# A change to a kernel

A Trainium2 kernel in raw Bass. Each change is traced through the code before it is run; then its result is given, and at the end why.

## The inputs

From the reference program:

~~~python
kernel_name = 'mk_decoder_postln_d4_seqx_r8_efa6a5'
~~~

The reference program's inputs, by name, type and shape:

~~~text
x: float32 [8, 256, 128]
ctx_1024: float32 [8, 64, 128]
mask_BxS2_ik0: int32 [8, 64]
mask_BxS2_bf1: bool [8, 64]
L0_attn_Wq: float32 [128, 128]
L0_attn_Wk: float32 [128, 128]
L0_attn_Wv: float32 [128, 128]
L0_attn_W_G: float32 [128, 128]
L0_attn_W_O: float32 [128, 128]
L0_xattn_Wq: float32 [128, 128]
L0_xattn_bq: float32 [128]
L0_xattn_Wk: float32 [128, 128]
L0_xattn_bk: float32 [128]
L0_xattn_Wv: float32 [128, 128]
L0_xattn_bv: float32 [128]
L0_xattn_Wo: float32 [128, 128]
L0_xattn_bo: float32 [128]
L0_ffn_Wr: float32 [128, 8]
L0_ffn_br: float32 [8]
L0_ffn_W1: float32 [8, 128, 512]
L0_ffn_b1: float32 [8, 512]
L0_ffn_W2: float32 [8, 512, 128]
L0_ffn_b2: float32 [8, 128]
L1_attn_Wq: float32 [128, 128]
L1_attn_bq: float32 [128]
L1_attn_Wk: float32 [128, 128]
L1_attn_bk: float32 [128]
L1_attn_Wv: float32 [128, 128]
L1_attn_bv: float32 [128]
L1_attn_W1: float32 [128, 128]
L1_attn_b1: float32 [128]
L1_attn_W2: float32 [512, 128]
L1_attn_b2: float32 [512]
L1_attn_W3: float32 [128, 512]
L1_attn_b3: float32 [128]
L1_xattn_key_matrix: float32 [128, 128]
L1_xattn_value_matrix: float32 [128, 128]
L1_ffn_Wr: float32 [128, 8]
L1_ffn_br: float32 [8]
L1_ffn_W1: float32 [8, 128, 256]
L1_ffn_b1: float32 [8, 256]
L1_ffn_W2: float32 [8, 256, 128]
L1_ffn_b2: float32 [8, 128]
L2_attn_Wq: float32 [128, 128]
L2_attn_Wk: float32 [128, 128]
L2_attn_Wv: float32 [128, 128]
L2_xattn_Wq: float32 [128, 128]
L2_xattn_bq: float32 [128]
L2_xattn_Wk: float32 [128, 128]
L2_xattn_bk: float32 [128]
L2_xattn_Wv: float32 [128, 128]
L2_xattn_bv: float32 [128]
L2_xattn_Wo: float32 [128, 128]
L2_xattn_bo: float32 [128]
L2_ffn_base_w: float32 [128, 128]
L2_ffn_base_b: float32 [128]
L2_ffn_gate_w: float32 [10, 128]
L2_ffn_lora_A: float32 [8, 16, 128]
L2_ffn_lora_B: float32 [8, 128, 16]
L3_attn_w_qkv: float32 [128, 3072]
L3_attn_w_out: float32 [1024, 128]
L3_attn_b_out: float32 [128]
L3_attn_ln_gamma: float32 [128]
L3_attn_ln_beta: float32 [128]
L3_xattn_Wq: float32 [128, 128]
L3_xattn_bq: float32 [128]
L3_xattn_Wk: float32 [128, 128]
L3_xattn_bk: float32 [128]
L3_xattn_Wv: float32 [128, 128]
L3_xattn_bv: float32 [128]
L3_xattn_Wo: float32 [128, 128]
L3_xattn_bo: float32 [128]
L3_ffn_weight: float32 [128, 128]
L3_ffn_gamma: float32 [128]
L3_ffn_beta: float32 [128]
~~~

## The kernel

This version passes the check below. Parts that the changes do not touch are left out, as marked.

~~~python
import numpy as np
import concourse.bass as bass
from concourse import mybir
from contextlib import ExitStack
ALU = mybir.AluOpType
ACT = mybir.ActivationFunctionType
AX = mybir.AxisListType
F32 = mybir.dt.float32
BF16 = mybir.dt.bfloat16
I32 = mybir.dt.int32
U32 = mybir.dt.uint32
U8 = mybir.dt.uint8
B, S, D, SK = 8, 256, 128, 64
P = 128
# ... lines 15 to 96 left out
    def made(self, name):
        k, _, count = self.place[name]
        return self.full[k], count
    def copied(self, name):
        k, _, count = self.place[name]
        return self.read_[k], count
class Own:
    def __init__(self, eng, step_sem, psum, sig):
        self.eng, self.step_sem, self.psum, self.sig = eng, step_sem, psum, sig
# ... lines 106 to 112 left out
    def flag(self, name):
        return self._next(self.sig(name), name)
    def read(self, product):
        self.last = self.psum.copied(product)
        return self.last[0]
    def own(self):
        return self.last
def decoder(nc, x, ctx_t, ctx_d, keep0, keep3, weights, bcols, rows, b2s, out):
    ctx = ExitStack()
    with ctx:
# ... lines 123 to 137 left out
        psum = Psum(ctx.enter_context(nc.psum_tensor("banks", [P, 8, CH], F32)), bank_full, bank_read)
# ... lines 139 to 258 left out
        V, A, G, PE = nc.vector, nc.scalar, nc.gpsimd, nc.tensor
# ... lines 260 to 306 left out
        def end_act(act, L, c):
            act.eng.wait_ge(*psum.made(f"{L}.xT{c}"))
            A.copy(XT[:, chunk(c)], psum.view(f"{L}.xT{c}")).then_inc(act.read(f"{L}.xT{c}"), 1)
        def add_bias_pool(pool, L, before, bias, chunks=range(NC)):
# ... lines 311 to 326 left out
        def move_act(act, product, dst):
            act.eng.wait_ge(*psum.made(product))
            v = psum.view(product)
            A.copy(dst, v).then_inc(act.read(product), 1)
# ... lines 331 to 335 left out
        class ret:
            a = Carve(False)
            QT, KT = a(T), a(T)
# ... lines 339 to 348 left out
        def retention_pe(pe):
# ... lines 350 to 364 left out
            def scores(k):
# ... lines 366 to 370 left out
                for hh in range(2):
                    key = ret.KM[:, k % 4, hh]
                    PE.matmul(v[:, hh, 0:256], key[:, 0:128], ret.QT[:, b * S:b * S + S], start=True, stop=True)
                    ins = PE.matmul(v[:, hh, 256:384], key[:, 128:256], ret.QT[:, b * S + 128:b * S + S],
                                    start=True, stop=True)
                ins.then_inc(psum.filled(f"ret.s{k}"), 1)
            def values(m):
# ... lines 378 to 383 left out
                for key_block in range(2):
                    for h in range(4):
# ... lines 386 to 391 left out
                        else:
                            ins = PE.matmul(v[32 * h:32 * h + 32, half * S + 128:half * S + S], values, sd[:, 256:384],
                                            start=False, stop=True, skip_group_check=True)
# ... lines 395 to 422 left out
        def retention_act(act):
            for c in range(NC):
                end_act(act, "in", c)
            for c in range(NC):
# ... lines 427 to 432 left out
                A.activation(ret.SG[:, ctiles(c)], ret.VG[:, ctiles(c), D:2 * D], ACT.Exp, scale=-1.0)\
# ... lines 434 to 516 left out
        class Cross:
# ... lines 518 to 645 left out
            def rounds_act(self, act, first, last):
                L = self.L
                self.exp_act(act, first)
                for t in range(first, last):
# ... lines 650 to 655 left out
                    A.copy(self.ET[:, (t // 2) % 2, :, t % 2], v).then_inc(act.read(f"{L}.eT{t}"), 1)
# ... lines 657 to 673 left out
            def exp_act(self, act, t):
                act.eng.wait_ge(*psum.copied(f"{self.L}.s{t}"))
                e = self.SS[:, t % 3]
                A.activation(e, e, ACT.Exp).then_inc(act.flag(self.L + ".exp"), 1)
# ... lines 678 to 723 left out
            def start_dve(self, dve):
# ... lines 725 to 734 left out
                kt = self.KT.rearrange("p b k -> p (b k)")
                if self.keep is not None:
                    V.scalar_tensor_tensor(kt, v[:, 0:NB * SK], bcol(self.p + "_bk"),
                                           self.keepf.rearrange("p b k -> p (b k)"), ALU.add, ALU.mult)\
                        .then_inc(dve.read(f"{L}.k"), 1)
                else:
                    V.tensor_scalar(kt, v[:, 0:NB * SK], bcol(self.p + "_bk"), None, ALU.add)\
# ... lines 742 to 812 left out
        class Moe:
# ... lines 814 to 925 left out
            def exp_act(self, act, c):
                act.eng.wait_ge(sig(self.L + ".shifted"), c + 1)
                A.activation(self.EL[:, ctiles(c)], self.EL[:, ctiles(c)], ACT.Exp).then_inc(act.flag(self.L + ".exp"), 1)
            def gates_act(self, act, c):
                act.eng.wait_ge(*psum.made(f"{self.L}.gT{c}"))
                v = psum.view(f"{self.L}.gT{c}")
                A.copy(self.GT[:, chunk(c)], v[0:8]).then_inc(act.read(f"{self.L}.gT{c}"), 1)
            def hidden_act(self, act, i):
                for j in range(self.J):
                    if self.act_share(j):
# ... lines 936 to 938 left out
                        A.activation(self.HT[:, i % 2, j], v, ACT.Relu,
# ... lines 940 to 1041 left out
        class cos:
            a = Carve(True)
            QKV = a(4, 3 * D)
            QT, KT = a(CH), a(CH)
# ... lines 1046 to 1053 left out
        def cosine_pe(pe, c, between=nothing):
# ... lines 1055 to 1084 left out
            for b in range(2):
                pe.wait_ge(*psum.copied(f"cos.pT{2 * c + b}"))
                for kt in range(2):
                    ins = PE.matmul(v[:, b * S:b * S + S], cos.QKV[:, 2 * b + kt, 2 * D:3 * D],
                                    cos.PT[:, b, kt, :], start=kt == 0, stop=kt == 1)
# ... lines 1090 to 1110 left out
        def turn_probs_pe(pe, name, src, local, b, ready, count):
            pe.wait_ge(sig(ready), count)
            v = psum.take(pe, f"{name}.pT{b}")
            for kt in range(2):
                for t in range(2):
                    ins = PE.transpose(v[:, kt * S + t * P:kt * S + t * P + P], src[:, 2 * local + t, tile(kt)], ident[:])
            ins.then_inc(psum.filled(f"{name}.pT{b}"), 1)
        def cosine_act(act, c, between=nothing):
            for t in range(4):
                act.eng.wait_ge(*psum.copied(f"cos.qkv{4 * c + t}"))
                for j in range(2):
                    act.eng.wait_ge(*act.own())
                    ins = A.activation(cos.sq, cos.QKV[:, t, j * D:j * D + D], ACT.Square,
# ... lines 1124 to 1132 left out
            for b in range(2):
# ... lines 1134 to 1136 left out
                for t in range(2):
                    i = 2 * b + t
                    ins = A.activation(cos.PR[:, i], v[:, t * S:t * S + S], ACT.Exp, bias=cos.nb[:, i:i + 1],
# ... lines 1140 to 1149 left out
            A.activation(cos.H1, psum.view(f"cos.h1{c}"), ACT.Relu, bias=bcol("L1_attn_b1"))\
                .then_inc(act.read(f"cos.h1{c}"), 1)
            between(4)
            for j in range(0, 4, 2):
                act.eng.wait_ge(*psum.made(f"cos.h2{c}.{j}"))
                A.activation(cos.H2[:, j], psum.view(f"cos.h2{c}.{j}"), ACT.Relu, bias=bcol("L1_attn_b2", j))\
# ... lines 1156 to 1210 left out
        class one:
            a = Carve(False)
            a(moe0.WORDS)
            KT = a(NB, SK)
# ... lines 1215 to 1249 left out
        def one_start_act(act):
            act.eng.wait_ge(*psum.made("one.k"))
            v = psum.view("one.k")
            A.copy(one.KT.rearrange("p b k -> p (b k)"), v[:, 0:NB * SK]).then_inc(act.read("one.k"), 1)
            act.eng.wait_ge(*psum.made("one.v"))
            v = psum.view("one.v")
            A.copy(one.VV.rearrange("p b k -> p (b k)"), v[0:64, 0:NB * D]).then_inc(act.read("one.v"), 1)
        def one_act(act, c, between=nothing):
# ... lines 1258 to 1260 left out
            for t in range(4):
                ins = A.activation(one.PR[:, t], v[:, t * SK:t * SK + SK], ACT.Exp, bias=one.mx[:, t:t + 1],
# ... lines 1263 to 1269 left out
            A.copy(one.PT, v[0:64]).then_inc(act.read(f"one.pT{c}"), 1)
# ... lines 1271 to 1295 left out
        class spm:
            a = Carve(False)
            QT, KT = a(T), a(T)
# ... lines 1299 to 1323 left out
        def sparse_values_pe(pe, c):
# ... lines 1325 to 1327 left out
            for b in (2 * c, 2 * c + 1):
                pe.wait_ge(*psum.copied(f"spm.pT{b}"))
                for t in range(2):
                    at = tile((b % 2) * 2 + t)
                    for kt in range(2):
                        ins = PE.matmul(v[:, at], spm.PT[:, b % 2, kt, tile(t)], spm.VV[:, 2 * b + kt, :],
                                        start=kt == 0, stop=kt == 1)
# ... lines 1335 to 1339 left out
        def sparse_shift_act(act, c):
            for b in (2 * c, 2 * c + 1):
# ... lines 1342 to 1344 left out
                for t in range(2):
                    i = 2 * b + t
                    ins = A.activation(spm.Z[:, i], v[:, t * S:t * S + S], ACT.Identity, bias=spm.mx[:, i:i + 1],
# ... lines 1348 to 1377 left out
        def sort_dve(dve, c, first, last):
            rows_of = lambda a, w: a.rearrange("p t (n w) -> p (t n) w", w=w)
            for j in range(first, last):
# ... lines 1381 to 1384 left out
                i, o = rows_of(src, w), rows_of((spm.SA, spm.SB)[j % 2], w)
# ... lines 1386 to 1542 left out
            for c in range(NC):
                x_t_ready(pe, "x2", c)
                for half in range(2):
                    v = psum.take(pe, f"lora.lz{c}{half}")
                    for t in range(2):
                        ins = PE.matmul(v[:, t * 138:t * 138 + 138], XT[:, tile(4 * c + 2 * half + t)],
                                        WS[:, w0:w0 + 138], start=True, stop=True)
                    ins.then_inc(psum.filled(f"lora.lz{c}{half}"), 1)
            for c in range(NC):
                pe.wait_ge(sig("lora.z"), c + 1)
                turn_pe(pe, "lora.z", lora.LZ[:, :, 10:138], c)
            for c in range(NC):
                pe.wait_ge(*psum.copied(f"lora.zT{c}"))
                v = psum.take(pe, f"lora.out{c}")
                for t in range(4):
                    PE.matmul(v[:, tile(t)], XT[:, tile(4 * c + t)], W("L2_ffn_base_w"), start=True, stop=False)
                    ins = PE.matmul(v[:, tile(t)], lora.ZT[:, tile(4 * c + t)], W("L2_ffn_lora_B"),
                                    start=False, stop=True)
                ins.then_inc(psum.filled(f"lora.out{c}"), 1)
            for c in range(NC):
                end_pe(pe, "lora", c)
        def lora_act(act):
            for c in range(NC):
                act.eng.wait_ge(sig("lora.shifted"), c + 1)
                A.activation(lora.EL[:, ctiles(c)], lora.EL[:, ctiles(c)], ACT.Exp).then_inc(act.flag("lora.exp"), 1)
            for c in range(NC):
                move_act(act, f"lora.zT{c}", lora.ZT[:, chunk(c)])
            for c in range(NC):
                end_act(act, "lora", c)
        def lora_dve(dve):
            for c in range(NC):
                for half in range(2):
                    dve.eng.wait_ge(*psum.made(f"lora.lz{c}{half}"))
                    v = psum.view(f"lora.lz{c}{half}")
                    t = 4 * c + 2 * half
                    V.tensor_copy(lora.LZ[:, t:t + 2], v[:, 0:276].rearrange("p (t n) -> p t n", t=2)).then_inc(dve.read(f"lora.lz{c}{half}"), 1)
                dve.eng.wait_ge(*dve.own())
                for t in range(4 * c, 4 * c + 4):
                    V.max(lora.M8[:, t], lora.LZ[:, t, 0:10]).then_inc(dve.step(), 1)
                dve.eng.wait_ge(*dve.own())
                for t in range(4 * c, 4 * c + 4):
                    V.max_index(lora.I8[:, t], lora.M8[:, t], lora.LZ[:, t, 0:10]).then_inc(dve.step(), 1)
                V.tensor_tensor(lora.EL[:, ctiles(c)], lora.LZ[:, ctiles(c), 0:8],
                                           bc(lora.M8[:, ctiles(c), 0], 2, 8), ALU.subtract).then_inc(dve.flag("lora.shifted"), 1)
                dve.eng.wait_ge(*dve.own())
                V.tensor_copy(lora.IF[:, ctiles(c)], lora.I8[:, ctiles(c)]).then_inc(dve.step(), 1)
            for c in range(NC):
                g, h2, ex = lora.G[:, ctiles(c)], lora.H2[:, ctiles(c)], bc(expert[:], 1, 4)
                dn, zr = lora.dn[:, ctiles(c)], lora.zr[:, ctiles(c)]
                dve.eng.wait_ge(*dve.own())
                V.tensor_tensor(g, ex, bc(lora.IF[:, ctiles(c), 0], 2, 8), ALU.is_equal).then_inc(dve.step(), 1)
                V.tensor_tensor(h2, ex, bc(lora.IF[:, ctiles(c), 1], 2, 8), ALU.is_equal).then_inc(dve.step(), 1)
                dve.eng.wait_ge(*dve.own())
                V.tensor_tensor(g, g, h2, ALU.add).then_inc(dve.step(), 1)
                dve.eng.wait_ge(*dve.own())
                dve.eng.wait_ge(sig("lora.exp"), c + 1)
                V.tensor_tensor(g, g, lora.EL[:, ctiles(c)], ALU.mult).then_inc(dve.step(), 1)
                dve.eng.wait_ge(*dve.own())
                V.tensor_reduce(dn, g, AX.X, ALU.add).then_inc(dve.step(), 1)
                dve.eng.wait_ge(*dve.own())
                V.tensor_scalar(zr, dn, 0.0, None, ALU.is_equal).then_inc(dve.step(), 1)
                dve.eng.wait_ge(*dve.own())
                V.tensor_tensor(dn, dn, zr, ALU.add).then_inc(dve.step(), 1)
                dve.eng.wait_ge(*dve.own())
                V.reciprocal(dn, dn).then_inc(dve.step(), 1)
                dve.eng.wait_ge(*dve.own())
                V.tensor_scalar(dn, dn, 32.0 / 16.0, None, ALU.mult).then_inc(dve.step(), 1)
                dve.eng.wait_ge(*dve.own())
                V.tensor_tensor(g, g, bc(dn, 2, 8), ALU.mult).then_inc(dve.step(), 1)
                dve.eng.wait_ge(*dve.own())
                for t in range(4 * c, 4 * c + 4):
                    z = lora.LZ[:, t, 10:138].rearrange("p (e r) -> p e r", e=8)
                    ins = V.tensor_tensor(z, z, bc(lora.G[:, t], 2, 16), ALU.mult)
                    if t % 4 < 3:
                        ins.then_inc(dve.step(), 1)
                ins.then_inc(dve.flag("lora.z"), 1)
            end_dve(dve, "lora", "lora.out", XB)
        def lora_pool(pool):
            add_bias_pool(pool, "lora", "x2", "L2_ffn_base_b")
            end_pool(pool, "lora")
# ... lines 1623 to 1629 stand in the diff
            HL = a(2, 2 * P, dt=BF16)
            E = a(2, 4, 2, S)
            ES = a(2, 4, S)
            rc = a(S)
            OT = a(2, 8, S)
            Y = XB
        def big_pe(pe):
            head = lambda h: slice(32 * h, 32 * h + 32)
            pe.wait_ge(w_loaded[6], 16)
            wq = W("L3_attn_w_qkv")
            def project(n):
                b, g = divmod(n, 8)
                if n % 16 == 0:
                    pe.wait_ge(*psum.copied(f"lora.xT{b // 2}"))
                v = psum.take(pe, f"big.qk{n}")
                PE.matmul(v[:, 0:S], wq[:, tile(g)], XT[:, b * S:b * S + S], start=True, stop=True)
                PE.matmul(v[:, S:2 * S], wq[:, 1024 + g * P:1024 + g * P + P], XT[:, b * S:b * S + S],
                          start=True, stop=True).then_inc(psum.filled(f"big.qk{n}"), 1)
                v = psum.take(pe, f"big.v{n}")
                for t in range(2):
                    ins = PE.matmul(v[:, tile(t)], XT[:, tile(2 * b + t)], wq[:, 2048 + g * P:2048 + g * P + P],
                                    start=True, stop=True)
                ins.then_inc(psum.filled(f"big.v{n}"), 1)
            def maxima(n):
                pe.wait_ge(sig("big.qk16"), n + 1)
                for pair in range(2):
                    v = psum.take(pe, f"big.m{n}.{pair}", 2)
                    for t in range(2):
                        for hh in range(2):
                            rows_of = head(2 * pair + hh)
                            ins = PE.matmul(v[:, hh, t * S:t * S + S], big.QK16[rows_of, n % 2, tile(t)],
                                            big.QK16[rows_of, n % 2, S:2 * S], start=True, stop=True)
                    ins.then_inc(psum.filled(f"big.m{n}.{pair}"), 1)
            def shifts(n):
                pe.wait_ge(sig("big.shift"), n + 1)
                v = psum.take(pe, f"big.hT{n}")
                for t in range(2):
                    ins = PE.transpose(v.bitcast(BF16)[:, tile(t)],
                                       shift_parts[:, n % 2, t].rearrange("p h w -> p (h w)"), ident16[:])
                ins.then_inc(psum.filled(f"big.hT{n}"), 1)
            def scores(n):
                pe.wait_ge(*psum.copied(f"big.hT{n}"))
                for pair in range(2):
                    v = psum.take(pe, f"big.e{n}.{pair}", 2)
                    for hh in range(2):
                        rows_of = head(2 * pair + hh)
                        PE.matmul(v[:, hh].rearrange("p (a q) -> p a q", a=2), ones16[rows_of, :],
                                  bc(big.HL[rows_of, n % 2], 1, 2), start=True, stop=True)
# ... lines 1678 to 1685 stand in the diff
                pe.wait_ge(*psum.copied(f"big.v{n}"))
                v = psum.take(pe, f"big.o{n}")
                for kt in range(2):
                    for h in range(4):
                        PE.matmul(v[32 * h:32 * h + 32, 0:S], big.VV[:, n % 4, kt, 32 * h:32 * h + 32],
                                  big.E[:, n % 2, h, kt, :], start=kt == 0, stop=kt == 1)
                for h in range(4):
                    ins = PE.matmul(v[32 * h:32 * h + 32, S:2 * S], ones32[:], big.ES[:, n % 2, h, :],
# ... lines 1694 to 1715 stand in the diff
        def big_output_pe(pe, b):
            pe.wait_ge(*psum.copied(f"big.o{8 * b + 7}"))
            v = psum.take(pe, f"big.out{b}")
            for t in range(2):
                for g in range(8):
                    ins = PE.matmul(v[:, tile(t)], big.OT[:, b % 2, g, tile(t)], W("L3_attn_w_out")[:, tile(g)],
                                    start=g == 0, stop=g == 7)
# ... lines 1723 to 1733 stand in the diff
                A.copy(big.VV[:, n % 4].rearrange("p a d -> p (a d)"),
                       psum.view(f"big.v{n}")[:, 0:2 * P]).then_inc(act.read(f"big.v{n}"), 1)
            def shift_copy(n):
                if n >= 2:
                    act.eng.wait_ge(*psum.made(f"big.e{n - 2}.1"))
# ... lines 1739 to 1750 stand in the diff
                    act.eng.wait_ge(*psum.made(f"big.e{n}.{pair}"))
# ... lines 1752 to 1767 stand in the diff
                for pair in range(2):
                    dve.eng.wait_ge(*psum.made(f"big.m{n}.{pair}"))
                    v = psum.view(f"big.m{n}.{pair}").rearrange("p h (t k) -> p h t k", t=2)
                    V.tensor_reduce(big.mx[:, 2 * pair:2 * pair + 2], v, AX.X, ALU.max,
                                    negate=True).then_inc(dve.read(f"big.m{n}.{pair}"), 1)
                if n >= 2:
                    dve.eng.wait_ge(*psum.made(f"big.hT{n - 2}"))
                dve.eng.wait_ge(*dve.own())
                V.tensor_copy(shift_parts[:, n % 2, :, :, 0], mx).then_inc(dve.step(), 1)
                dve.eng.wait_ge(*dve.own())
                V.tensor_tensor(shift_parts[:, n % 2, :, :, 1], mx, shift_parts[:, n % 2, :, :, 0],
                                ALU.subtract).then_inc(dve.flag("big.shift"), 1)
            def divide(n):
                b, g = divmod(n, 8)
                dve.eng.wait_ge(*dve.own())
                dve.eng.wait_ge(*psum.made(f"big.o{n}"))
                v = psum.view(f"big.o{n}")
# ... lines 1785 to 1802 stand in the diff
            dve.eng.wait_ge(*psum.made(f"big.out{b}"))
            v = psum.view(f"big.out{b}")[:, 0:2 * P].rearrange("p (t d) -> p t d", t=2)
            V.tensor_tensor(R[:, 2 * b:2 * b + 2], v, bc(row("L3_attn_b_out"), 1, 2),
                            ALU.add).then_inc(dve.read(f"big.out{b}"), 1)
        def big_norm_dve(dve, c, part):
            y, r = big.Y[:, ctiles(c)], R[:, ctiles(c)]
            if part == 0:
                norm_stats(dve, c, r, "bign", 1e-6)
            if part == 1:
                norm_apply(dve, c, r, y, "bign")
                dve.eng.wait_ge(*dve.own())
                V.tensor_tensor(y, y, bc(row("L3_attn_ln_gamma"), 1, 4), ALU.mult).then_inc(dve.step(), 1)
                dve.eng.wait_ge(*dve.own())
                V.tensor_tensor(y, y, bc(row("L3_attn_ln_beta"), 1, 4), ALU.add).then_inc(dve.step(), 1)
                dve.eng.wait_ge(*dve.own())
                V.tensor_tensor(r, y, X[:, ctiles(c)], ALU.add).then_inc(dve.step(), 1)
                end_sum_dve(dve, "big", c)
            if part == 2:
                end_norm_dve(dve, "big", c)
        def big_last_sum_dve(dve):
            big_bias_dve(dve, NB - 1)
            big_norm_dve(dve, 1, 0)
        def big_last_norm_dve(dve):
            big_norm_dve(dve, 1, 1)
            big_norm_dve(dve, 1, 2)
        def big_pool(pool):
            for n in range(GROUPS):
                if n >= 2:
                    pool.eng.wait_ge(*psum.made(f"big.o{n - 2}"))
                pool.eng.wait_ge(*psum.copied(f"big.e{n}.1"))
                G.tensor_tensor(big.ES[:, n % 2], big.E[:, n % 2, :, 0], big.E[:, n % 2, :, 1],
                                ALU.add).then_inc(pool.flag("big.sums"), 1)
                if n == 19:
                    norm_rstd(pool, 0, "bign")
                if n == 21:
                    norm_rstd(pool, 0, "big")
        def absmax_dve(dve, c):
            norm_stats(dve, c, X[:, ctiles(c)], "fin", EPS)
            V.tensor_copy(XALL[:, bass.ds(step * NT + 4 * c, 4), :], X[:, ctiles(c)]).then_inc(dve.step(), 1)
            y = R[:, ctiles(c)]
            normed_dve(dve, c, X[:, ctiles(c)], y, "fin")
            dve.eng.wait_ge(*dve.own())
            V.tensor_reduce(ABSMAX[:, bass.ds(step * NT + 4 * c, 4)], y, AX.X, ALU.max,
                            apply_absolute_value=True).then_inc(dve.step(), 1)
        def normed_dve(dve, c, src, y, name):
            norm_apply(dve, c, src, y, name)
            dve.eng.wait_ge(*dve.own())
            V.tensor_tensor(y, y, bc(row("L3_ffn_gamma"), 1, 4), ALU.mult).then_inc(dve.step(), 1)
            dve.eng.wait_ge(*dve.own())
            V.tensor_tensor(y, y, bc(row("L3_ffn_beta"), 1, 4), ALU.add).then_inc(dve.step(), 1)
        NCH = B // 2
        KEPT = NCH - NC
        class last:
            a = Carve(False)
            amax, scale, inv, f = a(1), a(1), a(1), a(1)
            wsum, wtot, delta, ndelta = a(1), a(1), a(1), a(1)
            tern, neg, aw = a(D), a(D), a(D)
            sums, tots = a(2), a(2)
            tern16 = a(D, dt=BF16)
            Q = a(2, 4, D)
            Q16 = a(NCH, 4, D, dt=BF16)
            QT = a(NCH, 4 * P, dt=BF16)
            RR = a(NCH, 4, D)
            OUT = a(NCH, 4, D)
        def last_ffn():
            ROUND = 1.5 * 2.0 ** 23
            RMAX, RADD = bass.bass_isa.ReduceOp.max, bass.bass_isa.ReduceOp.add
            psum.reset()
            with nc.Block(no_gpsimd_drain=True) as block:
                @block.tensor
                def _(pe):
                    for c in range(NCH):
                        pe.wait_ge(sig("last.q"), c + 1)
                        v = psum.take(pe, f"last.qT{c}").bitcast(BF16)
                        for t in range(4):
                            ins = PE.transpose(v[:, tile(t)], last.Q16[:, c, t], ident16[:])
                        ins.then_inc(psum.filled(f"last.qT{c}"), 1)
                    pe.wait_ge(sig("last.tern16"), 1)
                    for c in range(NCH):
                        pe.wait_ge(*psum.copied(f"last.qT{c}"))
                        v = psum.take(pe, f"last.y{c}")
                        for t in range(4):
# ... lines 1885 to 1955 left out
                def _(eng):
                    act = Own(eng, act_step, psum, sig)
                    for c in range(NCH):
                        eng.wait_ge(*psum.made(f"last.qT{c}"))
                        v = psum.view(f"last.qT{c}").bitcast(BF16)
                        A.copy(last.QT[:, c], v[:, 0:4 * P]).then_inc(act.read(f"last.qT{c}"), 1)
# ... lines 1962 to 2079 left out
~~~

## The check

Each version is built for the chip and then run in the instruction-level simulator with its race detector on. The run must end, and the outputs must be finite and agree with the reference within bounds. A version can fail by a data race, a semaphore race, a deadlock, NaN or inf, wrong values, a read of memory that it has not written, or a refusal by the build. The simulator fills memory that was never written with NaN and refuses most reads of bytes that still belong to an earlier tile. The race detector takes semaphore waits and drains, with what follows from them, as order. Queue order serves between TensorE's matmuls and transposes, except in the row-tile case below; on another engine it does not order a compute instruction's write after an earlier compute instruction's read, whatever the distance. It also counts as data races, when nothing orders them, two engines on one PSUM bank and 32-partition quadrant, reads included; two matmuls from different row tiles of one tiling mode into one bank and quadrant; and two Pool instructions in which different Q7 cores both read or both write the same 16 partitions, the cores being counted from each operand's start partition. A wait on an engine's compute instruction covers its earlier compute instructions. Most reads of SBUF or PSUM bytes last written under another tensor's name are refused, padding included.

## Change 1, to the kernel above

~~~diff
--- before.py
+++ after.py
@@ -1623,7 +1623,7 @@
         GROUPS = NB * 8
         class big:
             a = Carve(False)
-            QK = a(3, 2 * S)
+            QK = a(4, 2 * S)
             QK16 = a(2, 2 * S, dt=BF16)
             VV = a(4, 2, P)
             mx = a(4, 2)
@@ -1678,8 +1678,8 @@
                     for kt in range(2):
                         for hh in range(2):
                             rows_of = head(2 * pair + hh)
-                            ins = PE.matmul(v[:, hh, kt * S:kt * S + S], big.QK[rows_of, n % 3, S + kt * P:S + kt * P + P],
-                                            big.QK[rows_of, n % 3, 0:S], start=False, stop=True, skip_group_check=True)
+                            ins = PE.matmul(v[:, hh, kt * S:kt * S + S], big.QK[rows_of, n % 4, S + kt * P:S + kt * P + P],
+                                            big.QK[rows_of, n % 4, 0:S], start=False, stop=True, skip_group_check=True)
                     ins.then_inc(psum.filled(f"big.e{n}.{pair}"), 1)
             def values(n):
                 pe.wait_ge(sig("big.sums"), n + 1)
@@ -1694,22 +1694,23 @@
                                     start=True, stop=True)
                 ins.then_inc(psum.filled(f"big.o{n}"), 1)
             project(0)
+            maxima(0)
             project(1)
-            maxima(0)
+            project(2)
             shifts(0)
             for n in range(GROUPS + 1):
-                if n + 2 < GROUPS:
-                    project(n + 2)
                 if n + 1 < GROUPS:
                     maxima(n + 1)
                 if n < GROUPS:
                     scores(n)
-                if n + 1 < GROUPS:
-                    shifts(n + 1)
                 if n >= 1:
                     values(n - 1)
                 if n >= 9 and n % 8 == 1:
                     big_output_pe(pe, n // 8 - 1)
+                if n + 3 < GROUPS:
+                    project(n + 3)
+                if n + 1 < GROUPS:
+                    shifts(n + 1)
                 if n == 25:
                     end_pe(pe, "big", 0)
             big_output_pe(pe, NB - 1)
@@ -1723,11 +1724,14 @@
             ins.then_inc(psum.filled(f"big.out{b}"), 1)
         def big_act(act):
             def copies(n):
-                if n >= 3:
-                    act.eng.wait_ge(*psum.made(f"big.e{n - 3}.1"))
+                if n >= 4:
+                    act.eng.wait_ge(*psum.made(f"big.e{n - 4}.1"))
                 act.eng.wait_ge(*psum.made(f"big.qk{n}"))
                 v = psum.view(f"big.qk{n}")
-                A.copy(big.QK[:, n % 3], v).then_inc(act.read(f"big.qk{n}"), 1)
+                if n >= 2:
+                    act.eng.wait_ge(*psum.made(f"big.m{n - 2}.1"))
+                A.copy(big.QK16[:, n % 2], v).then_inc(act.flag("big.qk16"), 1)
+                A.copy(big.QK[:, n % 4], v).then_inc(act.read(f"big.qk{n}"), 1)
                 if n >= 4:
                     act.eng.wait_ge(*psum.made(f"big.o{n - 4}"))
                 act.eng.wait_ge(*psum.made(f"big.v{n}"))
@@ -1739,12 +1743,10 @@
                 act.eng.wait_ge(*psum.made(f"big.hT{n}"))
                 A.copy(big.HL[:, n % 2], psum.view(f"big.hT{n}").bitcast(BF16)[:, 0:2 * P])\
                     .then_inc(act.read(f"big.hT{n}"), 1)
-            copies(0)
-            copies(1)
+            for n in range(3):
+                copies(n)
             shift_copy(0)
             for n in range(GROUPS):
-                if n + 2 < GROUPS:
-                    copies(n + 2)
                 for pair in range(2):
                     if n >= 2:
                         act.eng.wait_ge(*psum.made(f"big.o{n - 2}"))
@@ -1752,16 +1754,13 @@
                     A.activation(big.E[:, n % 2, 2 * pair:2 * pair + 2].rearrange("p a b q -> p a (b q)"),
                                  psum.view(f"big.e{n}.{pair}"), ACT.Exp,
                                  scale=32 ** -0.5).then_inc(act.read(f"big.e{n}.{pair}"), 1)
+                if n + 3 < GROUPS:
+                    copies(n + 3)
                 if n + 1 < GROUPS:
                     shift_copy(n + 1)
                 if n == 25:
                     end_act(act, "big", 0)
         def big_dve(dve):
-            def halves(n):
-                if n >= 2:
-                    dve.eng.wait_ge(*psum.made(f"big.m{n - 2}.1"))
-                dve.eng.wait_ge(*psum.copied(f"big.qk{n}"))
-                V.tensor_copy(big.QK16[:, n % 2], big.QK[:, n % 3]).then_inc(dve.flag("big.qk16"), 1)
             def maxima(n):
                 mx = big.mx.rearrange("p h t -> p t h")
                 dve.eng.wait_ge(*dve.own())
@@ -1785,18 +1784,14 @@
                 V.reciprocal(big.rc, v[:, S:2 * S]).then_inc(dve.step(), 1)
                 dve.eng.wait_ge(*dve.own())
                 V.tensor_tensor(big.OT[:, b % 2, g], v[:, 0:S], big.rc, ALU.mult).then_inc(dve.read(f"big.o{n}"), 1)
-            halves(0)
-            halves(1)
             maxima(0)
             for n in range(GROUPS + 1):
+                if n + 1 < GROUPS:
+                    maxima(n + 1)
                 if n >= 10 and n % 8 == 2:
                     big_bias_dve(dve, n // 8 - 1)
                 if n in (19, 21, 23):
                     big_norm_dve(dve, 0, (n - 19) // 2)
-                if n + 1 < GROUPS:
-                    maxima(n + 1)
-                if n + 2 < GROUPS:
-                    halves(n + 2)
                 if n >= 1:
                     divide(n - 1)
         def big_bias_dve(dve, b):
~~~

### Trace

1. The diff, hunk by hunk.
- `QK = a(3, 2 * S)` becomes `a(4, 2 * S)`: 2 KiB more per partition, and later carves shift.
- `scores` indexes QK by `n % 4`.
- PE order becomes project 0, maxima 0, projects 1 and 2, shifts 0. Each trip is then maxima(n+1), scores(n), values(n-1), output, project(n+3), shifts(n+1), `end_pe`.
- ACT `copies` waits for e{n-4}.1, and also writes QK16 with flag `big.qk16`.
- ACT order: three copies first, then `copies(n + 3)` after the exps.
- DVE loses `halves`, and runs `maxima(n + 1)` ahead of `big_bias_dve`, the norms and `divide`.

2. QK ring. ACT writes `big.QK[:, n % 4]` after `psum.made(f"big.e{n - 4}.1")`. For n=4, slot 0 was read by scores(0). e0.1 is the later pair, and matmuls complete in program order (the Trainium skill, TensorE page), so both pairs are done. For n=31, slot 3 waits for e27.1. On the read side, `scores(n)` waits for `copied(big.hT{n})`. ACT increments that after copies(n) on its own queue, and a wait covers earlier instructions. The ring closes.

3. QK16 ring. The slot is `n % 2`, and the write waits for `made(big.m{n - 2}.1)`. For n=2 that is m0.1, and PE now issues maxima(0) before project(2), so it can be met. For n=31 it is m29.1. `maxima(n)` waits for `sig("big.qk16")` at n+1, and ACT makes one flag per copies, in order. DVE no longer flags this name in the printed code, so there is one writer. ACT may read PSUM and write BF16 to SBUF, so the operands are legal. Both copies read qk{n}, and the bank's release is on the later one. This closes.

4. Removed `halves` carried the DVE wait for `copied(big.qk{n})`. Does any DVE line still read QK? The printed `maxima` reads only the m banks and mx. Nothing is left uncovered. The first writes into shifted carve space follow project(0). PE reaches that after both `end_pe(pe, "lora", c)`, which depend on the end of the lora work. The growth is small.

5. Semaphore order between ACT and PE. ACT trip n runs copies(n+3), which needs e{n-1}.1, m{n+1}.1, o{n-1}, qk{n+3} and v{n+3}. PE trip n issues maxima(n+1), scores(n), values(n-1) and project(n+3) in that order, so all are issued by then. At n=0, copies(3) needs m1.1, qk3 and v3. At n=15, copies(18) needs e14.1, m16.1 and o14. At n=28, copies(31) needs e27.1, m29.1 and o27. By named waits alone there is no cycle.

6. Banks. The tensor has 8 banks, and `take` waits for the previous holder to be copied. Its body is left out. The names advance through 8 banks, and a two-bank take must be adjacent because `v[:, hh]` is one view. With banks handed out in rotation, a normal trip takes 4+4+1+2+1 = 12. maxima(n+1) lands on e(n-1), which ACT trip n-1 has read. scores(n) lands on o(n-2), qk(n+2), v(n+2) and hT(n). o(n-2) is read by DVE `divide` at trip n-1, and ACT has handled the others. values(n-1) lands on m(n+1).0, read by DVE at trip n. Normal trips run on.

7. Output trips. NB is 4, since `XT` is gated by `lora.xT{b // 2}` with two chunks and B is 8 over two steps (`NCH = B // 2`). GROUPS is then 32, and outputs fall at n = 9, 17 and 25. out{b} is read only by `big_bias_dve`, on DVE at n = 10, 18 and 26. The new DVE order at n=10 is `maxima(11)`, then bias(0). So out0's bank stays held until m11.0 and m11.1 are made. Does PE need that bank before m11.1? Let out0 be bank p. Then qk12, v12 and hT10 take p+1, p+2 and p+3, and m11 takes p+4 to p+7. With no skipped bank, p+8 is first wanted by e10.0, after m11.1. That case closes, by a margin of zero banks.

8. A skipped bank removes the margin. A pair cannot start at bank 7, so it moves to bank 0. If p=1: qk12=2, v12=3, hT10=4, m11.0=5,6, and m11.1 moves from 7 to 0,1. Bank 1 is out0. PE waits for out0 to be copied, and DVE waits for `made(big.m11.1)` before it reads out0. The same happens at p=3: hT10=6, m11.0=0,1, m11.1=2,3. For p=5 or 7 there is no collision at this trip. The starting bank of this phase is not printed.

9. Trip 25 adds another take. After output 2 come project(28), shifts(26), then `if n == 25: end_pe(pe, "big", 0)`, which must fill big.xT0, since `end_act` reads `psum.view(f"{L}.xT{c}")`. From out2 at p: qk28=p+1, v28=p+2, hT26=p+3, xT0=p+4, m27.0=p+5,p+6, m27.1=p+7,p+8. p+8 is out2's own bank even with no skip, and a skip brings the bank no later than this same maxima. PE's take for m27.1 therefore waits for `dve.read("big.out2")`.

10. DVE at n=26: `maxima(n + 1)` is maxima(27), whose second pass runs `dve.eng.wait_ge(*psum.made("big.m27.1"))`. Only after that does `big_bias_dve(dve, 2)` run. PE cannot fill m27.1 until that bias. This is a two-engine cycle. Could another engine release out2? `big_bias_dve` holds the only read. In the old order, bias came before maxima on DVE, so out2 was released as soon as it was made.

11. Is `end_pe` itself reachable? It needs DVE's norm parts at n = 19, 21 and 23, now after maxima(24) at the latest. Pool's rstd at n = 19 and 21 depends on earlier e and o. PE reaches trip 25 unless trip 9 or 17 has already stopped it. XT chunk 0 serves only projects 0 to 15, so its rewrite is harmless.

12. Weighing. The SBUF rings and flags hold, and no new race appears. The fault is the DVE swap: out's reader stands behind maxima of a group whose last bank, under a rotation of 8 banks, is out's. It is certain at trip 25 under rotation and possible earlier. The one unseen point is the placement rule inside `take`, where a different choice of bank could avoid the cycle. The forecast is a hang with PE waiting for a bank and DVE waiting for m27.1.

Verdict before the run: it deadlocks (chance of passing: 30 in 100).

### Result

The version deadlocked.

~~~text
DeadlockException: Deadlock detected!
simulate(): machine quiescent with 8 timeline(s) still parked — deadlock:
  Core 0: ACT waits for PE, PE waits for ACT.
  The program has branches, so an instruction said to be still to come may never run.
  Core 0: ACT is stuck at I-4979 (Activation, kernel.py:1754): bank_full2 (Sem115) is 63 and must be >= 64. PE I-208 (Matmult, kernel.py:357) adds 1 on each pass of its loop, and PE is stuck in that loop at I-2756; 100 more instructions would add to it.
  Core 0: PE is stuck at I-2756 (EventSemaphore, just before kernel.py:1660): bank_read1 (Sem122) is 42 and must be >= 43. ACT I-4223 (TensorCopy, kernel.py:309) adds 1 on each pass of its loop, and ACT is stuck in that loop at I-4979; 57 more instructions would add to it.
  Core 0: PL is stuck at I-7769 (TensorTensor, kernel.py:1828): bank_read4 (Sem125) is 59 and must be >= 60. ACT I-4229 (TensorCopy, kernel.py:330) adds 1 on each pass of its loop, and ACT is stuck in that loop at I-4979; 96 more instructions would add to it.
  Core 0: DVE is stuck at I-7027 (TensorReduce, kernel.py:1770): bank_full0 (Sem113) is 65 and must be >= 66. PE I-200 (Matmult, kernel.py:305) adds 1 on each pass of its loop, and PE is stuck in that loop at I-2756; 105 more instructions would add to it.
  Core 0: SP is stuck at I-7876 (EventSemaphore, just before kernel.py:1967): barrier_Pool_Activation_PE_DVE_SP_release (Sem97) is 0 and must be >= 1. PL I-7878 (EventSemaphore, just afte
~~~

## Trying a fix

Step 8 found it, in its p=1 case: PE's bank_read1 wait (42 of 43) is out's bank, DVE's bank_full0 is m's second pair, ACT's bank_full2 is the following e. A repair must put `big_bias_dve` ahead of DVE's `maxima(n + 1)`; the printed message is cut.

~~~diff
--- before.py
+++ after.py
@@ -1787,8 +1787,8 @@
             maxima(0)
             for n in range(GROUPS + 1):
+                if n >= 10 and n % 8 == 2:
+                    big_bias_dve(dve, n // 8 - 1)
                 if n + 1 < GROUPS:
                     maxima(n + 1)
-                if n >= 10 and n % 8 == 2:
-                    big_bias_dve(dve, n // 8 - 1)
                 if n in (19, 21, 23):
                     big_norm_dve(dve, 0, (n - 19) // 2)
~~~

DVE now waits only for out, which PE issues in the trip before, and releases its bank before asking for the next maxima. The out matmuls need divisions that DVE has already queued, so no new cycle appears. The norms stay behind maxima, and their left-out waits are the chief risk, with a race in the new ACT copies or a second bank cycle hidden by the first. A pass is likely. Chance of passing: 85 in 100.

The patched version passed the check.

The run confirms that moving the bias ahead of `maxima(n + 1)` ends the deadlock; it was not run on a chip. The patch cures the fault and keeps the rings, the ACT copies and PE's order. It gives up DVE's maxima before the bias, on three trips. "must" is too strong: PE could likely issue each of these `big_output_pe` calls one trip later, after `maxima(11)`, `maxima(19)` or `maxima(27)`. That bank 1 was out's rests on the left-out `take`.

## Why change 1 failed

The rule is that a bank is retaken only after its read is counted, so an engine that owes that read may not first wait for a product that needs the bank. It comes from the message and the code's bank counters. The message names ACT for `bank_read1`, because ACT's copies also add to that counter; that the missing count is DVE's read of out is inferred from the order of the takes, and the patched run agrees. Before the change DVE ran the bias ahead of the next maxima, and this freed out. A chip would hang too, since these semaphore waits are in the program (not run).

The trace in hindsight. The forecast was right. One sentence of step 4 is false, without effect on the verdict: the printed `maxima` also reads `shift_parts[:, n % 2, :, :, 0]`, not only the m banks and mx. The trip 25 of step 12 is that of the output; PE's wait for out2's bank falls in maxima(27), on trip 26. Step 10 decided it: DVE waits for `made(big.m27.1)` ahead of the bias that alone frees out. Step 9 with p=1 gives m27.1 the same banks that step 8 gives m11.1, so the printed text does not settle which group hung. Steps 6 to 9 rest on the left-out body of `take`, and step 9 also on `end_pe`. The deadlock answers the open doubt of step 12, whether placement avoids the cycle. The patched version, which moves only the bias, passed, so the norms could stay behind maxima.

To carry over. When a reorder on one engine puts a wait for a newer PSUM product ahead of the only read of an older one, count the bank takes between the two, skipped banks and occasional extra takes included, against the 8 banks.
